# Preparation phase of layer 0: the bias-added node features move from a GpSimd add in SBUF to TensorE accumulation in PSUM, with the VectorE steps reordered

A Trainium2 kernel in raw Bass, reviewed for correctness before it was run.

## The reference

~~~python
import numpy as np
import jax
import jax.numpy as jnp
def _softmax(x, axis=-1):
    return jax.nn.softmax(x, axis=axis)
def _gelu(x):
    return jax.nn.gelu(x, approximate=True)
def _silu(x):
    return jax.nn.silu(x)
def _sigmoid(x):
    return jax.nn.sigmoid(x)
def _layernorm(x, axis=-1, eps=1e-05):
    m = jnp.mean(x, axis=axis, keepdims=True)
    v = jnp.var(x, axis=axis, keepdims=True)
    return (x - m) / jnp.sqrt(v + eps)
def _scatter_add(tgt, idx, src, axis=0):
    return tgt.at[idx].add(src)
def _segment_sum(src, seg, n):
    return jax.ops.segment_sum(src, seg, n)
kernel_name = 'mk_gnn_preln_d2_gnn_r8_046941'
def setup_inputs(seed: int=0):
    np.random.seed(seed)
    _w = jnp.asarray
    def _rec_inputs():
        import jax
        import jax.numpy as jnp
        _gk = jax.random.key(seed)
        x = -0.0002117 + 1 * jax.random.normal(jax.random.fold_in(_gk, 1), (6250, 256), jnp.float32)
        src = jax.random.randint(jax.random.fold_in(_gk, 2), (100000,), 0, 6250, jnp.int32)
        dst = jax.random.randint(jax.random.fold_in(_gk, 3), (100000,), 0, 6250, jnp.int32)
        _o = jnp.argsort(dst, stable=True)
        src = src[_o]
        dst = dst[_o]
        edge_attr_64 = 0.000279952 + 1.00013 * jax.random.normal(jax.random.fold_in(_gk, 11), (100000, 64), jnp.float32)
        return (x, src, dst, edge_attr_64)
    x, src, dst, edge_attr_64 = _rec_inputs()
    def _L0_gnn_setup():
        import jax, jax.numpy as jnp
        import numpy as np
        N = 12500
        E = 40000
        CIN = 256
        EDIM = 64
        EEMB = 256
        H = 1024
        LN_EPS = 1e-05
        def _ln(x, g, b):
            m = jnp.mean(x, axis=-1, keepdims=True)
            v = jnp.var(x, axis=-1, keepdims=True)
            return (x - m) * jax.lax.rsqrt(v + LN_EPS) * g + b
        key = jax.random.key(seed)
        ks = jax.random.split(key, 16)
        def w(k, i, o):
            return (jax.random.normal(k, (i, o), jnp.float32) / np.sqrt(i)).astype(jnp.float32)
        return {'x': jax.random.normal(ks[0], (N, CIN), jnp.float32), 'edge_index': jax.random.randint(ks[1], (2, E), 0, N, dtype=jnp.int64), 'edge_attr': jax.random.normal(ks[2], (E, EDIM), jnp.float32), 'eps': jnp.float32(0.0), 'ee_w1': w(ks[3], EDIM, EEMB), 'ee_b1': jnp.zeros((EEMB,), jnp.float32), 'ee_w2': w(ks[4], EEMB, CIN), 'ee_b2': jnp.zeros((CIN,), jnp.float32), 'w1': w(ks[5], CIN, H), 'b1': jnp.zeros((H,), jnp.float32), 'g1': jnp.ones((H,), jnp.float32), 'be1': jnp.zeros((H,), jnp.float32), 'w2': w(ks[6], H, H), 'b2': jnp.zeros((H,), jnp.float32), 'g2': jnp.ones((H,), jnp.float32), 'be2': jnp.zeros((H,), jnp.float32), 'w3': w(ks[7], H, CIN), 'b3': jnp.zeros((CIN,), jnp.float32), 'bn_g': jnp.ones((CIN,), jnp.float32), 'bn_b': jnp.zeros((CIN,), jnp.float32)}
    _L0_gnn_all = _L0_gnn_setup()
    _L0_gnn_in = {k: v for k, v in _L0_gnn_all.items() if k in ('eps', 'ee_w1', 'ee_b1', 'ee_w2', 'ee_b2', 'w1', 'b1', 'g1', 'be1', 'w2', 'b2', 'g2', 'be2', 'w3', 'b3', 'bn_g', 'bn_b')}
    del _L0_gnn_all
    def _L1_gnn_setup():
        import jax, jax.numpy as jnp
        import numpy as np
        N = 6250
        E = 100000
        F_IN = 256
        K = 8
        F_OUT = 32
        NEG_SLOPE = 0.2
        key = jax.random.key(seed)
        k1, k2, k3, k4, k5, k6 = jax.random.split(key, 6)
        x = jax.random.normal(k1, (N, F_IN), dtype=jnp.float32)
        edge_index = jax.random.randint(k2, (2, E), 0, N, dtype=jnp.int64)
        W = jax.random.normal(k3, (F_IN, K * F_OUT), dtype=jnp.float32) * (2.0 / (F_IN + K * F_OUT)) ** 0.5
        b = jax.random.uniform(k4, (K * F_OUT,), dtype=jnp.float32)
        a_src = jax.random.normal(k5, (1, K, F_OUT), dtype=jnp.float32) * (2.0 / (K * F_OUT + 1)) ** 0.5
        a_trg = jax.random.normal(k6, (1, K, F_OUT), dtype=jnp.float32) * (2.0 / (K * F_OUT + 1)) ** 0.5
        return {'x': x, 'edge_index': edge_index, 'W': W, 'b': b, 'a_src': a_src, 'a_trg': a_trg}
    _L1_gnn_all = _L1_gnn_setup()
    _L1_gnn_in = {k: v for k, v in _L1_gnn_all.items() if k in ('W', 'b', 'a_src', 'a_trg')}
    del _L1_gnn_all
    return {'x': x, 'src': src, 'dst': dst, 'edge_attr_64': edge_attr_64, 'L0_gnn_eps': _L0_gnn_in['eps'], 'L0_gnn_ee_w1': _L0_gnn_in['ee_w1'], 'L0_gnn_ee_b1': _L0_gnn_in['ee_b1'], 'L0_gnn_ee_w2': _L0_gnn_in['ee_w2'], 'L0_gnn_ee_b2': _L0_gnn_in['ee_b2'], 'L0_gnn_w1': _L0_gnn_in['w1'], 'L0_gnn_b1': _L0_gnn_in['b1'], 'L0_gnn_g1': _L0_gnn_in['g1'], 'L0_gnn_be1': _L0_gnn_in['be1'], 'L0_gnn_w2': _L0_gnn_in['w2'], 'L0_gnn_b2': _L0_gnn_in['b2'], 'L0_gnn_g2': _L0_gnn_in['g2'], 'L0_gnn_be2': _L0_gnn_in['be2'], 'L0_gnn_w3': _L0_gnn_in['w3'], 'L0_gnn_b3': _L0_gnn_in['b3'], 'L0_gnn_bn_g': _L0_gnn_in['bn_g'], 'L0_gnn_bn_b': _L0_gnn_in['bn_b'], 'L1_gnn_W': _L1_gnn_in['W'], 'L1_gnn_b': _L1_gnn_in['b'], 'L1_gnn_a_src': _L1_gnn_in['a_src'], 'L1_gnn_a_trg': _L1_gnn_in['a_trg']}
def reference(x, src, dst, edge_attr_64, L0_gnn_eps, L0_gnn_ee_w1, L0_gnn_ee_b1, L0_gnn_ee_w2, L0_gnn_ee_b2, L0_gnn_w1, L0_gnn_b1, L0_gnn_g1, L0_gnn_be1, L0_gnn_w2, L0_gnn_b2, L0_gnn_g2, L0_gnn_be2, L0_gnn_w3, L0_gnn_b3, L0_gnn_bn_g, L0_gnn_bn_b, L1_gnn_W, L1_gnn_b, L1_gnn_a_src, L1_gnn_a_trg):
    import jax
    import jax.numpy as jnp
    def _L0_gnn_ref(x, edge_index, edge_attr, eps, ee_w1, ee_b1, ee_w2, ee_b2, w1, b1, g1, be1, w2, b2, g2, be2, w3, b3, bn_g, bn_b):
        import jax, jax.numpy as jnp
        import numpy as np
        N = 12500
        E = 40000
        CIN = 256
        EDIM = 64
        EEMB = 256
        H = 1024
        LN_EPS = 1e-05
        def _ln(x, g, b):
            m = jnp.mean(x, axis=-1, keepdims=True)
            v = jnp.var(x, axis=-1, keepdims=True)
            return (x - m) * jax.lax.rsqrt(v + LN_EPS) * g + b
        n = x.shape[0]
        sl = jnp.arange(n, dtype=edge_index.dtype)
        ei = jnp.concatenate([edge_index, jnp.stack([sl, sl], axis=0)], axis=1)
        ea = jnp.concatenate([edge_attr, jnp.zeros((n, edge_attr.shape[1]), edge_attr.dtype)], axis=0)
        src, dst = (ei[0], ei[1])
        e = jax.nn.relu(ea @ ee_w1 + ee_b1) @ ee_w2 + ee_b2
        msg = x[src] + e
        agg = jax.ops.segment_sum(msg, dst, num_segments=n)
        h = (1.0 + eps) * x + agg
        h = jax.nn.relu(_ln(h @ w1 + b1, g1, be1))
        h = jax.nn.relu(_ln(h @ w2 + b2, g2, be2))
        y = h @ w3 + b3
        out = x + y
        out = _ln(out, bn_g, bn_b)
        return jax.nn.relu(out)
    def _L1_gnn_ref(x, edge_index, W, b, a_src, a_trg):
        import jax, jax.numpy as jnp
        import numpy as np
        N = 6250
        E = 100000
        F_IN = 256
        K = 8
        F_OUT = 32
        NEG_SLOPE = 0.2
        n = x.shape[0]
        loops = jnp.arange(n, dtype=edge_index.dtype)
        src = jnp.concatenate([edge_index[0], loops])
        trg = jnp.concatenate([edge_index[1], loops])
        h_prime = (x @ W + b).reshape(n, K, F_OUT)
        h_src = jnp.sum(h_prime * a_src, axis=2)
        h_trg = jnp.sum(h_prime * a_trg, axis=2)
        e = h_src[src] + h_trg[trg]
        e = jax.nn.leaky_relu(e, negative_slope=NEG_SLOPE)
        e = e - jnp.max(e)
        exp_e = jnp.exp(e)
        denom = jax.ops.segment_sum(exp_e, trg, num_segments=n)
        alpha = exp_e / (denom[trg] + 1e-10)
        msg = h_prime[src] * alpha[:, :, None]
        out = jax.ops.segment_sum(msg, trg, num_segments=n)
        return out.reshape(n, K * F_OUT)
    edge_index = jnp.stack([src, dst])
    h = jnp.maximum(_layernorm(x, axis=-1), 0.0)
    x = x + _L0_gnn_ref(h, edge_index, edge_attr_64, L0_gnn_eps, L0_gnn_ee_w1, L0_gnn_ee_b1, L0_gnn_ee_w2, L0_gnn_ee_b2, L0_gnn_w1, L0_gnn_b1, L0_gnn_g1, L0_gnn_be1, L0_gnn_w2, L0_gnn_b2, L0_gnn_g2, L0_gnn_be2, L0_gnn_w3, L0_gnn_b3, L0_gnn_bn_g, L0_gnn_bn_b)
    h = jnp.maximum(_layernorm(x, axis=-1), 0.0)
    x = x + _L1_gnn_ref(h, edge_index, L1_gnn_W, L1_gnn_b, L1_gnn_a_src, L1_gnn_a_trg)
    return x
_drawn_inputs = setup_inputs
def setup_inputs(seed=0):
    import zlib
    import numpy as np
    out = dict(_drawn_inputs(seed))
    spreads = {'L0_gnn_ee_b1': (0.0, 0.322),
     'L0_gnn_ee_b2': (0.0, 0.1),
     'L0_gnn_b1': (0.0, 2.0),
     'L0_gnn_g1': (1.0, 0.2),
     'L0_gnn_be1': (0.0, 0.285),
     'L0_gnn_b2': (0.0, 0.1),
     'L0_gnn_g2': (1.0, 0.2),
     'L0_gnn_be2': (0.0, 0.27),
     'L0_gnn_b3': (0.0, 0.1),
     'L0_gnn_bn_g': (1.0, 0.2),
     'L0_gnn_bn_b': (0.0, 0.1)}
    factors = {'L1_gnn_a_trg': 23.262, 'L1_gnn_a_src': 3.138}
    for name, (base, spread) in spreads.items():
        noise = np.random.default_rng([zlib.crc32(name.encode()), seed]).standard_normal(out[name].shape)
        drawn = base * np.exp(spread * noise) if base else spread * noise
        out[name] = jnp.asarray(drawn.astype(out[name].dtype))
    for name, factor in factors.items():
        out[name] = (out[name] * factor).astype(out[name].dtype)
    return out
~~~

## The kernel before

This version passed the check below.

Parts that the change does not touch are left out, as marked.

~~~python
from contextlib import ExitStack
import concourse.bass as bass
from concourse import mybir
F32, F16, I32, I16 = mybir.dt.float32, mybir.dt.float16, mybir.dt.int32, mybir.dt.int16
BF16 = mybir.dt.bfloat16
ALU = mybir.AluOpType
ACT = mybir.ActivationFunctionType
AX = mybir.AxisListType.X
PE, DVE = mybir.EngineType.PE, mybir.EngineType.DVE
P = 128
N, D, E, ED, H = 6250, 256, 100000, 64, 1024
TN = 125
NT = N // TN
CB = 4
BE = CB * P
RING = 4
NB = -(-E // (BE * RING)) * RING
NBP = NB + RING
NCH = NBP * CB
KH, KD = H // P, D // P
HEADS, HD = 8, 32
TW = D + HEADS
AW = D + 2 * HEADS
LN_EPS = 1e-5
SLOPE = 0.2
GUARD = 1e-10
WS = 64.0
PG = 5
WROWS = KD + KH + KH * D // H
FAR = -1.0e30
CAP = 87.0
def build(nc, t, out):
    with ExitStack() as ctx:
        keep = Memory(nc, ctx)
        dram = {
            "tab0": nc.dram_tensor("tab0_scratch", (N, 2 * D), F16, kind="Internal").ap(),
            "tab1": nc.dram_tensor("tab1_scratch", (N, TW), F32, kind="Internal").ap(),
            "x1": nc.dram_tensor("x1_scratch", (N, D), F32, kind="Internal").ap(),
            "sched": nc.dram_tensor("sched_scratch", (2, NBP + 4), I32, kind="Internal").ap(),
            "spans": nc.dram_tensor("spans_scratch", (NBP + 4, 2), I32, kind="Internal").ap(),
        }
        sb = {"cols_in": keep.sem("cols_in")}
        for name, shape, dt in [
            ("acc", [P, NT, 2 * D], F32),
            ("ident", [P, P], F32), ("iota16", [P, TN], F16),
            ("negbase", [P, NT], F32), ("nodeid", [P, NT], F32),
            ("st", [P, NT, 2 * HEADS], F32),
            ("lneps", [P, 1], F32), ("rstd0", [P, NT], F32), ("nmr0", [P, NT], F32),
            ("srcs", [P, NCH], I32),
        ]:
            sb[name] = keep.sb(name, shape, dt)
        with ExitStack() as first:
            layer0 = Memory(nc, first)
            for name, shape, dt in [
                ("w", [P, WROWS, 2, H], F16),
            ]:
                sb[name] = layer0.sb(name, shape, dt)
            with ExitStack() as edge_mlp:
                for name, shape, dt in [("ewa", [P, D], F16), ("ewb", [ED + 2, D], F16), ("dsts", [P, NCH + CB], F32)]:
                    sb[name] = Memory(nc, edge_mlp).sb(name, shape, dt)
                stale = prepare(nc, t, dram, sb)
                edges0(nc, t, dram, sb)
            nodes(nc, t, dram, sb, stale)
        maxima, selfmax, ctrg, x1_tail = edges1(nc, t, dram, sb, keep)
        finish(nc, t, dram, sb, maxima, selfmax, ctrg, x1_tail, out)
class Memory:
    def __init__(self, nc, ctx):
        self.nc, self.ctx, self.sems = nc, ctx, []
    def sb(self, name, shape, dt):
        return self.ctx.enter_context(self.nc.sbuf_tensor(name, shape, dt))
    def ps(self, name, shape, dt=F32):
        return self.ctx.enter_context(self.nc.psum_tensor(name, shape, dt))
    def sem(self, name):
        self.sems.append(self.ctx.enter_context(self.nc.semaphore(name)))
        return self.sems[-1]
def prepare(nc, t, dram, sb):
    with ExitStack() as ctx:
        m = Memory(nc, ctx)
        acc, rstd, nmr = sb["acc"], sb["rstd0"], sb["nmr0"]
        CH = NT // PG
        HALF = 112
        icol = m.sb("icol", [P, P], I32)
        idiag = m.sb("idiag", [P, P], I32)
        ineg = m.sb("ineg", [P, NT], I32)
        inode = m.sb("inode", [P, NT], I32)
        ithr = m.sb("ithr", [P, NT - 1], I32)
        thr = m.sb("thr", [P, NT - 1], F32)
        b2bc = m.sb("p_b2bc", [TN, D], F32)
        eps1 = m.sb("eps1", [P, 1], F32)
        er = m.sb("er", [P, D], F32)
        ebr = m.sb("ebr", [ED + 2, D], F32)
        ebh = m.sb("ebh", [ED + 2, D], F16)
        stat = m.sb("stat", [TN, NT, 6], F32)
        mv = m.sb("mv", [TN, NT, 2], F32)
        ht = m.sb("ht", [TN, 2, PG, D], F32)
        tb = m.sb("tb", [TN, 2, PG, 2 * D], F16)
        half = NBP // 2
        drow = m.sb("drow", [half, 2, BE], I32)
        ext = m.sb("ext", [half, 4], F32)
        cmp_ = m.sb("cmp_", [half, 4, NT - 1], F32)
        tile = m.sb("tile", [half, 4], F32)
        sched_sb = m.sb("sched_sb", [half, 2, 2], I32)
        spans_sb = m.sb("spans_sb", [half, 2, 2], I32)
        ld_x = [m.sem(f"ld_x{c}") for c in range(CH)]
        ld_small, ld_dst, cols_in = m.sem("ld_small"), m.sem("ld_dst"), sb["cols_in"]
        iotas = m.sem("iotas")
        consts = m.sem("consts")
        eb_split, ewb_done = m.sem("eb_split"), m.sem("ewb_done")
        var_ready, sd_ready, coef_ready = m.sem("var_ready"), m.sem("sd_ready"), m.sem("coef_ready")
        norm_ready, t_ready, hi_ready = m.sem("norm_ready"), m.sem("t_ready"), m.sem("hi_ready")
        tb_ready, t_free = m.sem("tb_ready"), m.sem("t_free")
        tb_stored = [m.sem(f"tb_stored{s}") for s in range(2)]
        dve_chain = m.sem("p_dve_chain")
        sched_ready, stored = m.sem("sched_ready"), m.sem("p_stored")
        x_v = t["x"].rearrange("(t p) c -> p t c", p=TN)
        tb_v = dram["tab0"].rearrange("(t p) c -> p t c", p=TN)
        splits = (slice(0, HALF), slice(HALF, TN))
        def tiles(c):
            return slice(c * PG, (c + 1) * PG)
        block = ctx.enter_context(nc.Block())
        @block.sync
        def _(sp):
            sp.dma_start(drow[:], t["dst_flat"].rearrange("(p j e) -> p j e", p=half, j=2)).then_inc(ld_dst, 16)
            for c in range(CH):
                for rows in splits:
                    sp.dma_start(acc[rows, tiles(c), 0:D], x_v[rows, tiles(c), :]).then_inc(ld_x[c], 16)
            sp.dma_start(sb["srcs"][:], t["src_cols"]).then_inc(stored, 16)
            sp.wait_ge(sched_ready, 1)
            sp.sem_inc(sched_ready, -1)
            sp.dma_start(dram["spans"][1:NBP + 1].rearrange("(p j) c -> p (j c)", j=2), spans_sb[:].rearrange("p j c -> p (j c)")).then_inc(stored, 16)
            sp.dma_start(dram["spans"][0:1], spans_sb[0:1, 0, :]).then_inc(stored, 16)
            for p in range(2):
                line = dram["sched"][p]
                sp.dma_start(line[1:NBP + 1].rearrange("(p j) -> p j", j=2), sched_sb[:, p, :]).then_inc(stored, 16)
                sp.dma_start(line[0:1].unsqueeze(0), sched_sb[0:1, p, 0:1]).then_inc(stored, 16)
            for c in range(CH):
                sp.wait_ge(tb_ready, c + 1)
                for rows in splits:
                    sp.dma_start(tb_v[rows, tiles(c), :], tb[rows, c % 2]).then_inc(tb_stored[c % 2], 16)
            sp.wait_ge(stored, 112)
            for s in range(2):
                sp.wait_ge(tb_stored[s], 32 * (CH // 2))
        @block.gpsimd
        def _(pool):
            pool.iota(icol[:], [[1, P]], base=0, channel_multiplier=0).then_inc(iotas, 1)
            pool.iota(idiag[:], [[1, P]], base=0, channel_multiplier=-1).then_inc(iotas, 1)
            pool.iota(ineg[:], [[-TN, NT]], base=0, channel_multiplier=0).then_inc(iotas, 1)
            pool.iota(inode[:], [[TN, NT]], base=0, channel_multiplier=1).then_inc(iotas, 1)
            pool.iota(ithr[:], [[TN, NT - 1]], base=TN, channel_multiplier=0).then_inc(iotas, 1)
            pool.dma_start(sb["dsts"][:], t["dst_cols"]).then_inc(cols_in, 16)
            pool.memset(acc[:, 0:NT // 2, D:2 * D], 0.0)
            pool.wait_ge(ld_small, 16 * 6)
            for c in range(CH):
                pool.wait_ge(norm_ready, c + 1)
                if c >= 2:
                    pool.wait_ge(t_free, c - 1)
                pool.tensor_tensor(ht[:, c % 2], acc[0:TN, tiles(c), 0:D], b2bc[:].unsqueeze(1).broadcast_to([TN, PG, D]),
                                   ALU.add).then_inc(t_ready, 1)
            pool.wait_ge(cols_in, 16)
        @block.scalar
        def _(act):
            act.dma_start(b2bc[:], t["L0_gnn_ee_b2"].partition_broadcast(TN)).then_inc(ld_small, 16)
            act.dma_start(er[0:ED, :], t["L0_gnn_ee_w1"]).then_inc(ld_small, 16)
            act.dma_start(er[ED:2 * ED, :], t["L0_gnn_ee_w1"]).then_inc(ld_small, 16)
            act.dma_start(ebr[0:ED, :], t["L0_gnn_ee_w1"]).then_inc(ld_small, 16)
            act.dma_start(ebr[ED:ED + 2, :], t["L0_gnn_ee_b1"].partition_broadcast(2)).then_inc(ld_small, 16)
            act.dma_start(eps1[:], t["L0_gnn_eps"].partition_broadcast(P)).then_inc(ld_small, 16)
            def deviation(c):
                act.wait_ge(var_ready, c + 1)
                act.activation(rstd[0:TN, tiles(c)], mv[:, tiles(c), 1], ACT.Sqrt, bias=sb["lneps"][0:TN, :]).then_inc(sd_ready, 1)
            def normalised(c):
                act.wait_ge(coef_ready, c + 1)
                for k in range(c * PG, (c + 1) * PG):
                    h = acc[0:TN, k, 0:D]
                    ins = act.activation(h, h, ACT.Relu, bias=nmr[0:TN, k:k + 1], scale=rstd[0:TN, k:k + 1])
                ins.then_inc(norm_ready, 1)
            def high(c):
                act.wait_ge(t_ready, c + 1)
                if c >= 2:
                    act.wait_ge(tb_stored[c % 2], 32 * (c // 2))
                act.activation(tb[:, c % 2, :, 0:D], ht[:, c % 2], ACT.Copy).then_inc(hi_ready, 1)
            act.wait_ge(consts, 1)
            act.activation(acc[:, NT // 2:NT, D:2 * D], sb["lneps"][:].unsqueeze(2).broadcast_to([P, NT - NT // 2, D]), ACT.Copy, scale=0.0)
            for c in range(CH + 2):
                if c >= 2:
                    high(c - 2)
                if c < CH:
                    deviation(c)
                    normalised(c)
            act.wait_ge(eb_split, 1)
            act.sem_inc(eb_split, -1)
            act.dma_start(sb["ewb"][ED:ED + 1, :], ebh[ED:ED + 1, :]).then_inc(ewb_done, 16)
            act.wait_ge(ewb_done, 16)
        @block.vector
        def _(dve):
            def settled(ins):
                ins.then_inc(dve_chain, 1)
                dve.wait_ge(dve_chain, 1)
                dve.sem_inc(dve_chain, -1)
            settled(dve.memset(sb["lneps"][:], LN_EPS))
            dve.sem_inc(consts, 1)
            dve.wait_ge(iotas, 5)
            settled(dve.tensor_copy(sb["iota16"][:], icol[:, 0:TN]))
            settled(dve.tensor_copy(sb["negbase"][:], ineg[:]))
            settled(dve.tensor_copy(sb["nodeid"][:], inode[:]))
            settled(dve.tensor_copy(thr[:], ithr[:]))
            settled(dve.tensor_scalar(sb["ident"][:], idiag[:], 0.0, None, ALU.is_equal))
            def stats(c):
                dve.wait_ge(ld_x[c], 32)
                for k in range(c * PG, (c + 1) * PG):
                    ins = dve.bn_stats(stat[:, k, :], acc[0:TN, k, 0:D])
                settled(ins)
                for k in range(c * PG, (c + 1) * PG):
                    ins = dve.bn_aggr(mv[:, k, :], stat[:, k, :])
                ins.then_inc(var_ready, 1)
            def coefficients(c):
                dve.wait_ge(sd_ready, c + 1)
                settled(dve.reciprocal(rstd[0:TN, tiles(c)], rstd[0:TN, tiles(c)]))
                dve.scalar_tensor_tensor(out=nmr[0:TN, tiles(c)], in0=mv[:, tiles(c), 0], scalar=-1.0, in1=rstd[0:TN, tiles(c)],
                                         op0=ALU.mult, op1=ALU.mult).then_inc(coef_ready, 1)
            def own(c):
                h = acc[0:TN, tiles(c), 0:D]
                dve.wait_ge(t_ready, c + 1)
                settled(dve.scalar_tensor_tensor(out=h, in0=h, scalar=eps1[0:TN, :], in1=ht[:, c % 2], op0=ALU.mult, op1=ALU.add))
            def low(c):
                dve.wait_ge(hi_ready, c + 1)
                settled(dve.tensor_tensor(tb[:, c % 2, :, D:2 * D], ht[:, c % 2], tb[:, c % 2, :, 0:D], ALU.subtract))
                dve.sem_inc(tb_ready, 1)
                dve.sem_inc(t_free, 1)
            dve.wait_ge(ld_dst, 16)
            for j in range(2):
                settled(dve.tensor_reduce(ext[:, j:j + 1], drow[:, j, :], AX, ALU.min))
                settled(dve.tensor_reduce(ext[:, 2 + j:3 + j], drow[:, j, :], AX, ALU.max))
            dve.wait_ge(ld_small, 16 * 6)
            settled(dve.tensor_scalar(eps1[:], eps1[:], 1.0, None, ALU.add))
            settled(dve.tensor_copy(sb["ewa"][:], er[:]))
            settled(dve.tensor_copy(ebh[:], ebr[:]))
            settled(dve.tensor_tensor(sb["ewb"][:], ebr[:], ebh[:], ALU.subtract))
            dve.sem_inc(eb_split, 1)
            stats(0)
            coefficients(0)
            settled(dve.tensor_tensor(cmp_[:], ext[:].unsqueeze(2).broadcast_to([half, 4, NT - 1]),
                                      thr[0:half, :].unsqueeze(1).broadcast_to([half, 4, NT - 1]), ALU.is_ge))
            settled(dve.tensor_reduce(tile[:], cmp_[:], AX, ALU.add))
            settled(dve.tensor_copy(sched_sb[:, 0, :], tile[:, 0:2]))
            settled(dve.tensor_scalar(sched_sb[:, 1, :], tile[:, 2:4], 1.0, None, ALU.add))
            dve.tensor_copy(spans_sb[:], sched_sb[:].rearrange("p c j -> p j c")).then_inc(sched_ready, 1)
            for c in range(CH + 2):
                if c >= 2:
                    low(c - 2)
                if 1 <= c < CH:
                    own(c - 1)
                if c + 1 < CH:
                    stats(c + 1)
                    coefficients(c + 1)
            own(CH - 1)
    return range(m.sems[0].num, m.sems[-1].num + 1)
def one_hot16(dve, out, iota_ps, dsts, negbase, b, tile):
    at = dsts[:, bass.ds(CB * (b + 1), CB)].unsqueeze(2).broadcast_to([P, CB, TN])
    return dve.scalar_tensor_tensor(out=out, in0=at, scalar=negbase[:, bass.ds(tile, 1)],
                                    in1=iota_ps.unsqueeze(1).broadcast_to([P, CB, TN]),
                                    op0=ALU.add, op1=ALU.is_equal)
def tiles_of(nc, engine, table, b, n):
    why = "the schedule counts the tile bounds that a dst has passed: 0 to NT - 1, and one more for ends"
    both = []
    for part, least in ((0, 0), (1, 1)):
        _, v = nc.values_load_multi_w_load_instructions(
            table[0:1, part, bass.ds(b + 1, n)], engines=[engine], min_val=least, max_val=NT - 1 + part,
            skip_runtime_bounds_check_because=why)
        both.append(v)
    return list(zip(*both))
def edges0(nc, t, dram, sb):
    with ExitStack() as ctx:
        m = Memory(nc, ctx)
        acc, iota16, negbase, ewa, ewb = sb["acc"], sb["iota16"], sb["negbase"], sb["ewa"], sb["ewb"]
        srcs = sb["srcs"]
        dsts = sb["dsts"]
        DEEP = 6
        FULL, REST = divmod(NB, DEEP)
        table = sb["st"][0:1].rearrange("p t c -> p (t c)")[:, 0:2 * (NBP + 4)].bitcast(I32).rearrange("p (c n) -> p c n", c=2)
        rows = m.sb("rows", [P, DEEP, CB, 2 * D], F16)
        ea = m.sb("ea", [P, 2, BE], F32)
        eab = m.sb("eab", [P, 2, BE], F16)
        eah = m.sb("eah", [ED + 2, 2, BE], F16)
        rh = m.sb("rh", [P, 2, CB, D], F16)
        rl = m.sb("rl", [P, 2, CB, D], F16)
        hot = m.sb("hot", [P, 3, CB, TN], F16)
        w = sb["w"]
        centred = m.sb("centred", [P, H], F32)
        wsum = m.sb("wsum", [P, 1], F32)
        wneg = m.sb("wneg", [P, 1], F32)
        wmean = m.sb("wmean", [P, WROWS], F32)
        TURNS = (NB // RING - 1) // WROWS
        assert 1 + WROWS * TURNS == NB // RING
        mlp_ps = m.ps("mlp_ps", [P, 2, CB, D])
        sum_ps = m.ps("sum_ps", [TN, 3, 2 * D])
        iota_ps = m.ps("e_iota_ps", [P, TN])[:]
        ld_tab = m.sem("ld_tab")
        rows_ready = [m.sem(f"rows_ready{s}") for s in range(DEEP)]
        ea_ready = [m.sem(f"ea_ready{s}") for s in range(2)]
        ea_free = m.sem("ea_free")
# ... lines 302 to 322 left out
        lines = m.sem("e_lines")
        block = ctx.enter_context(nc.Block())
        @block.sync
        def _(sp):
            sp.dma_start(table[:, :, 0:NBP + 1], dram["sched"][:, 0:NBP + 1].unsqueeze(0)).then_inc(ld_tab, 16)
            def load(b, s):
                eb = t["edge_t"][bass.ds(b, 1)].rearrange("a d e -> (a d) e")
# ... lines 330 to 350 left out
            with sp.Fori(NB // RING - TURNS, NB // RING) as i:
                turn(i)
        @block.gpsimd
        def _(pool):
            pool.memset(eah[ED:ED + 2, :, :], 1.0).then_inc(ones_ready, 1)
            for b in range(NB):
                if b >= DEEP:
                    pool.wait_ge(rows_free, b - DEEP + 1)
                for k in range(CB):
# ... lines 360 to 363 left out
                    ).then_inc(rows_ready[b % DEEP], 16)
        @block.scalar
        def _(act):
            def high_parts(s):
# ... lines 368 to 394 left out
            with act.Fori(0, WROWS) as r:
                with act.Fori(0, TURNS):
                    turn()
                row(r)
        @block.tensor
        def _(pe):
            def edge_mlp(s):
# ... lines 402 to 404 left out
                for k in range(CB):
                    e = slice(k * P, (k + 1) * P)
                    pe.matmul(mlp_ps[:, s, k, :], eab[:, s, e], ewa[:], start=True, stop=False)
                    ins = pe.matmul(mlp_ps[:, s, k, :], eah[:, s, e], ewb[:], start=False, stop=True)
                ins.then_inc(mlp_done, 1)
            def sums(out, h, ring, s):
                for k in range(CB):
                    lhs = hot[:, h, k, :]
                    pe.matmul(out[:, 0:D], lhs, rows[:, ring, k, 0:D], start=(k == 0), stop=False, skip_group_check=True)
                    pe.matmul(out[:, 0:D], lhs, rows[:, ring, k, D:2 * D], start=False, stop=False, skip_group_check=True)
                    pe.matmul(out[:, D:2 * D], lhs, rh[:, s, k, :], start=False, stop=False, skip_group_check=True)
                    ins = pe.matmul(out[:, D:2 * D], lhs, rl[:, s, k, :], start=False, stop=(k == CB - 1), skip_group_check=True)
                return ins
            pe.wait_ge(ld_tab, 16)
            pe.wait_ge(ones_ready, 1)
            pe.sem_inc(ones_ready, -1)
            edge_mlp(0)
            def body(tiles, i, u):
                s = u % 2
                edge_mlp(1 - s)
                lo, end = tiles[u]
                pe.wait_ge(hot_ready, 1)
                pe.sem_inc(hot_ready, -1)
# ... lines 428 to 436 left out
            with pe.Fori(0, FULL) as i:
                tiles = tiles_of(nc, PE, table, DEEP * i, DEEP)
                for u in range(DEEP):
                    body(tiles, i, u)
            tiles = tiles_of(nc, PE, table, DEEP * FULL, REST)
            for u in range(REST):
                body(tiles, FULL, u)
        @block.vector
        def _(dve):
            def low_parts(s):
# ... lines 447 to 449 left out
            def add(s, lo):
# ... lines 451 to 453 left out
                dve.sem_inc(sum_done, -1)
                a = acc[0:TN, bass.ds(lo, 1), :].rearrange("p a c -> p (a c)")
                dve.tensor_tensor(a, a, sum_ps[:, s, :], ALU.add).then_inc(chain_sem, 1)
            def used():
# ... lines 458 to 461 left out
            def add_extra(x):
                dve.wait_ge(xsum_done, 1)
                dve.sem_inc(xsum_done, -1)
                ax = acc[0:TN, bass.ds(x, 1), :].rearrange("p a c -> p (a c)")
                dve.tensor_tensor(ax, ax, sum_ps[:, 2, :], ALU.add).then_inc(x_chain, 1)
                dve.wait_ge(x_chain, 1)
# ... lines 468 to 504 left out
            def turn(i):
                tiles = tiles_of(nc, DVE, table, RING * i - 1, RING + 2)
                for u in range(RING):
                    b, s = RING * i + u, u % 2
                    if u or not isinstance(i, int):
                        advance(b, s, *tiles[u], tiles[u + 2][0])
                    else:
                        low_parts(1 - s)
                        low_activations(s)
                        main_hot(b + 1, 1 - s, tiles[u + 2][0])
            def row_mean(r):
                dve.wait_ge(w_loaded, 16)
# ... lines 517 to 541 left out
def nodes(nc, t, dram, sb, stale):
    with ExitStack() as ctx:
        m = Memory(nc, ctx)
        acc, ident, lneps, rstd0, nmr0 = sb["acc"], sb["ident"], sb["lneps"], sb["rstd0"], sb["nmr0"]
        w2e = m.sb("w2e", [P, KD, D], F32)
        ones = m.sb("ones", [P, P], F32)
# ... lines 548 to 585 left out
        spare = m.sb("n_spare", [1, 1], F32)
        z_ps = [m.ps(f"z{j}_ps", [P, 2, 512]) for j in (1, 2)]
        tv_ps = m.ps("tv_ps", [P, 3, TN])
        hv_ps = m.ps("hv_ps", [P, 3, TN])
        y_ps = m.ps("y_ps", [P, D])
        gp_ps = m.ps("gp_ps", [P, 512])
        t_ps, h_ps, v_ps = tv_ps[:, 0:KD, :], hv_ps[:, 0:KD, :], [hv_ps[:, KD, :], tv_ps[:, KD, :]]
        g_ps = gp_ps[:, 0:KD * TN].rearrange("p (k n) -> p k n", n=TN)
# ... lines 594 to 640 left out
        def has(i, back, ahead=0):
            return not isinstance(i, int) or 0 <= i + ahead - back < NT
        block = ctx.enter_context(nc.Block())
        @block.sync
        def _(sp):
            sp.dma_start(w2e[:], t["L0_gnn_ee_w2"].rearrange("(k p) n -> p k n", p=P)).then_inc(ld_w2e, 16)
# ... lines 647 to 664 left out
            sp.wait_ge(prow_stored, 16)
        @block.gpsimd
        def _(pool):
            def turnable(i, p):
                pool.tensor_copy(ur[:, p, :], acc[0:TN, bass.ds(i, 1), :].rearrange("p a c -> p (a c)")).then_inc(ur_ready, 1)
            turnable(0, 0)
            turnable(1, 1)
# ... lines 672 to 683 left out
            def body(i, p):
# ... lines 685 to 689 left out
                if has(i, 0):
                    pool.tensor_copy(acc[0:TN, bass.ds(i, 1), 0:TW].rearrange("p a c -> p (a c)"), zero[0:TN, :].broadcast_to([TN, TW]))
                if has(i, 0):
                    folded(0)
# ... lines 694 to 707 left out
            pool.sem_clear(stale)
        @block.tensor
        def _(pe):
            def turn(i, p):
                pe.wait_ge(ur_ready, 1)
                pe.sem_inc(ur_ready, -1)
                for k in range(KD):
                    ins = pe.transpose(t_ps[:, k, :], ur[:, p, D + k * P:D + (k + 1) * P], ident[0:TN, 0:TN])
                ins.then_inc(t_done, 1)
            def products(out, hi, lo, whi, wlo, n, ks=None, rows=False):
                for k in ks or range(n):
                    for q, (x_, w_) in enumerate(((hi, whi), (lo, whi), (hi, wlo))):
# ... lines 720 to 736 left out
            def output(ks):
                return products(y_ps[0:TN, 0:D], lambda k: ah[1][:, 0, k, :], lambda k: al[1][:, 0, k, :],
                                lambda k: w3(k, 0), lambda k: w3(k, 1), KH, ks, rows=True)
            def variance(j):
                pe.wait_ge(ssq_ready[j], 1)
                pe.sem_inc(ssq_ready[j], -1)
                pe.matmul(v_ps[j], ones[:], ssq[j], start=True, stop=True).then_inc(var_done[j], 1)
            pe.sem_inc(y_free, 1)
            pe.sem_inc(p_free, 1)
            FIRST = 3
            def make_h(i, p):
                pe.wait_ge(v1_read, 1)
                pe.sem_inc(v1_read, -1)
                for j in range(KD):
                    f = slice(j * P, (j + 1) * P)
                    pe.matmul(h_ps[:, j, :], w2e[:, 0, f], rt[:, 0, :], start=True, stop=False)
                    own = pe.matmul(h_ps[:, j, :], ur[:, p, f], ident[0:TN, 0:TN], start=False, stop=False)
                    if j == KD - 1:
                        own.then_inc(ur_free, 1)
                    ins = pe.matmul(h_ps[:, j, :], w2e[:, 1, f], rt[:, 1, :], start=False, stop=True)
                ins.then_inc(h_done, 1)
            def bias_sums():
                pe.wait_ge(ld_cols, 16)
                pe.wait_ge(ones_ready, 1)
                pe.matmul(y_ps[:, 0:KH], ones[:], cols["b1"][:], start=True, stop=True)
                pe.matmul(y_ps[:, KH:2 * KH], ones[:], cols["b2"][:], start=True, stop=True).then_inc(csum_done, 1)
            def scores():
                pe.wait_ge(ld_att, 32)
# ... lines 765 to 780 left out
            def body(i, p):
# ... lines 782 to 795 left out
                if has(i, 4):
# ... lines 797 to 800 left out
                    for k in range(KD):
                        ins = pe.transpose(g_ps[:, k, :], h2[:, k * P:(k + 1) * P], ident[0:TN, 0:TN])
                    ins.then_inc(g_done, 1)
                if has(i, 1):
# ... lines 805 to 813 left out
                if has(i, 4):
                    pe.wait_ge(h2_split, 1)
                    pe.sem_inc(h2_split, -1)
                    products(p_ps, lambda k: h2h[:, k, :], lambda k: h2l[:, k, :],
                             lambda k: waug16[:, k, 0, :], lambda k: waug16[:, k, 1, :], KD, rows=True).then_inc(p_done, 1)
                if has(i, 2):
                    pe.wait_ge(a_split[1], 1)
# ... lines 821 to 832 left out
            bodies(pe, body)
        @block.scalar
        def _(act):
            act.dma_start(pack[:], t["cols_pack"]).then_inc(ld_cols, 16)
# ... lines 837 to 921 left out
            bodies(act, body)
        @block.vector
        def _(dve):
            def settled(ins):
# ... lines 926 to 945 left out
            def score_parts():
# ... lines 947 to 949 left out
                for c in range(2):
                    dve.tensor_tensor(att[:, :, c * HEADS:(c + 1) * HEADS], head[:],
                                      acol[:, c, :].unsqueeze(2).broadcast_to([P, KD, HEADS]), ALU.mult)
                settled(dve.tensor_copy(bcb, bcol[:].unsqueeze(2).broadcast_to([P, KD, TN])))
                dve.sem_inc(att_ready, 1)
            def scores_kept():
# ... lines 956 to 979 left out
            def scaled(j):
                dve.wait_ge(rstd_ready, 1)
                dve.sem_inc(rstd_ready, -1)
                dve.tensor_tensor(z[j][:], z[j][:], rstd[j][:].unsqueeze(1).broadcast_to([P, KH, TN]), ALU.mult).then_inc(zn_ready[j], 1)
            def low(j, slot):
                dve.wait_ge(ah_ready[j], 1)
# ... lines 986 to 1096 left out
def edges1(nc, t, dram, sb, keep):
# ... lines 1098 to 1101 left out
    with ExitStack() as ctx:
        m = Memory(nc, ctx)
        acc, iota16, negbase, nodeid, ident, st = (
            sb["acc"], sb["iota16"], sb["negbase"], sb["nodeid"], sb["ident"], sb["st"])
        KT = TN + 1
        TC = 2 * HEADS
        PAIR = RING // 2
        DEEP = 2 * RING
# ... lines 1110 to 1131 left out
        spare = m.sb("a_spare", [1, 1], F32)
        ht_ps = [m.ps(f"ht{s}_ps", [P, CB, TC]) for s in range(2)]
        used_ps = m.ps("a_used_ps", [1, 1])
        sum_ps = [m.ps(f"sum{s}_ps", [TN, TW]) for s in range(3)]
        p_ps = m.ps("p_ps", [P, CB, HEADS])
        iota_ps = m.ps("iota_ps", [P, TN])
        ld_dst, ld_tab = m.sem("a_ld_dst"), m.sem("a_ld_tab")
        ld_x1 = m.sem("ld_x1")
# ... lines 1140 to 1160 left out
        LAST = NB // RING - 1
# ... lines 1162 to 1171 left out
        def await_(eng, sem, i, u, k=0, n=1):
# ... lines 1173 to 1175 left out
            else:
                eng.wait_ge(sem, n * u + k + 1)
                if (u, k) == (RING - 1, n - 1):
                    eng.sem_inc(sem, -n * RING)
        block = ctx.enter_context(nc.Block())
        @block.sync
        def _(sp):
            dst_rows = t["dst_flat"].rearrange("(b r e) -> b (r e)", r=PAIR, e=BE)
            def load(pair, h):
                sp.dma_start(dstb[:, h * PAIR:(h + 1) * PAIR, :].rearrange("p r e -> p (r e)"),
                             dst_rows[bass.ds(pair, 1)].broadcast_to([P, PAIR * BE])).then_inc(dstb_ready[h], 16)
            load(0, 0)
            sp.dma_start(table[:, 0:NBP + 1, :], dram["spans"][0:NBP + 1, :].unsqueeze(0)).then_inc(ld_tab, 16)
            load(1, 1)
            x1_v, fits = dram["x1"].rearrange("(t p) c -> p t c", p=TN), 2 * D - TW
            tab_v = dram["tab1"].rearrange("(t p) c -> p t c", p=TN)
            def load_x1(tiles):
                sp.dma_start(acc[0:TN, tiles, TW:2 * D], x1_v[:, tiles, 0:fits]).then_inc(ld_x1, 16)
                sp.dma_start(x1_tail[:, tiles, :], x1_v[:, tiles, fits:D]).then_inc(ld_x1, 16)
            def load_self(tile):
                sp.dma_start(hs[:], tab_v[:, bass.ds(tile, 1), 0:D].rearrange("p a c -> p (a c)")).then_inc(hs_ready, 16)
# ... lines 1197 to 1210 left out
            sp.wait_ge(ld_x1, 32 * (LAST + 2))
        @block.gpsimd
        def _(pool):
            for b in range(NB):
# ... lines 1215 to 1218 left out
                for k in range(CB):
# ... lines 1220 to 1223 left out
                    ).then_inc(rows_ready[b % DEEP], 16)
        @block.scalar
        def _(act):
            act.activation(tiny[:], sb["lneps"][0:1, :], ACT.Exp)
# ... lines 1228 to 1258 left out
            rounds(act, body)
        @block.tensor
        def _(pe):
            def targets(out, h, tile, first):
                for k in range(CB):
                    lhs = hot_t[0:KT, h, k * P:(k + 1) * P]
                    for q in range(3):
                        ins = pe.matmul(out[:, k, :], lhs, trg[0:KT, q, bass.ds(tile, 1), :].rearrange("p a c -> p (a c)"),
                                        start=(first and k == 0 and q == 0), stop=(q == 2), skip_group_check=True)
                return ins
            def other_targets(out, lo, end):
                with pe.If(end > lo + 1):
                    with pe.Fori(lo + 1, end) as x:
                        pe.wait_ge(xhot_t_ready, 1)
                        pe.sem_inc(xhot_t_ready, -1)
                        targets(out, RING, x, False).then_inc(xhot_t_free, 1)
            def sums(out, h, row):
                for k in range(CB):
# ... lines 1277 to 1284 left out
            def prepared(s, row, lo, end):
                targets(ht_ps[s], row, lo, True)
                other_targets(ht_ps[s], lo, end)
                pe.matmul(used_ps[:], ident[:, 0:1], ident[:, 0:1], start=True, stop=True).then_inc(ht_done, 1)
            pe.wait_ge(smax_in, 1)
            pe.sem_inc(smax_in, -1)
            pe.transpose(sum_ps[0][0:HEADS, 0:TN], part[:], ident[0:TN, 0:TN]).then_inc(smax_turned, 1)
            pe.wait_ge(diag_ready, 1)
            pe.sem_inc(diag_ready, -1)
            pe.matmul(sum_ps[1][:, 0:HEADS], ones[:, 0:TN], diag[:], start=True, stop=True).then_inc(smax_done, 1)
            pe.wait_ge(ld_tab, 16)
            pe.wait_ge(trg_ready, 1)
# ... lines 1297 to 1327 left out
            other_sums((NB - 1) % RING, *spans_of(nc, PE, table, NB - 1, 1)[0])
        @block.vector
        def _(dve):
            def settled(ins):
# ... lines 1332 to 1507 left out
def finish(nc, t, dram, sb, maxima, selfmax, ctrg, x1_tail, out):
    with ExitStack() as ctx:
# ... lines 1510 to 1517 left out
        FB = 5
# ... lines 1519 to 1522 left out
        ON_ACT = (3, 6, 9)
# ... lines 1524 to 1528 left out
        HALF = 112
        block = ctx.enter_context(nc.Block())
        @block.sync
        def _(sp):
            out_v = out.rearrange("(t p) c -> p t c", p=TN)
            for i in range(steps):
                tiles = slice(i * FB, (i + 1) * FB)
                sp.wait_ge(out_ready, i + 1)
                for rows in (slice(0, HALF), slice(HALF, TN)):
                    sp.dma_start(out_v[rows, tiles, :], acc[rows, tiles, 0:D]).then_inc(out_stored, 16)
            sp.wait_ge(out_stored, 32 * steps)
        @block.scalar
# ... lines 1541 to 1552 left out
        def _(pe):
            pe.wait_ge(mx_ready, 1)
            pe.sem_inc(mx_ready, -1)
            pe.transpose(turn_ps[:], mx[:], ident[:]).then_inc(turned, 1)
            pe.wait_ge(mrow_ready, 1)
            pe.sem_inc(mrow_ready, -1)
            pe.matmul(top_ps[:], ones[:], mrow[:], start=True, stop=True).then_inc(top_done, 1)
        @block.vector
        def _(dve):
# ... lines 1562 to 1584 left out
            for i in range(steps):
# ... lines 1586 to 1592 left out
                dve.tensor_tensor(a[:, :, 0:fits], a[:, :, 0:fits], acc[0:TN, tiles, TW:2 * D], ALU.add)
                dve.tensor_tensor(a[:, :, fits:D], a[:, :, fits:D], x1_tail[:, tiles, :], ALU.add).then_inc(out_ready, 1)
_PLAIN = ["x", "L0_gnn_eps", "L0_gnn_ee_w1", "L0_gnn_ee_b1", "L0_gnn_ee_w2", "L0_gnn_ee_b2", "L1_gnn_W"]
_COLS = ["L0_gnn_b1", "L0_gnn_g1", "L0_gnn_be1", "L0_gnn_b2", "L0_gnn_g2", "L0_gnn_be2",
         "L1_gnn_a_src", "L1_gnn_a_trg", "L1_gnn_b", "L0_gnn_ee_b1"]
_ROWS = ["L0_gnn_b3", "L0_gnn_bn_g", "L0_gnn_bn_b", "L1_gnn_b"]
def kernel(**inputs):
# ... lines 1600 to 1619 left out
    t = {n: nc.dram_tensor(n, v.shape, mybir.dt.from_np(v.dtype), kind="ExternalInput").ap() for n, v in a.items()}
    out = nc.dram_tensor("out", (N, D), F32, kind="ExternalOutput").ap()
# ... lines 1622 to 1625 left out
~~~

## The change

The preparation block needs h + b2 for every node tile, both for the fp16 high/low gather table and for the self-loop term. This version takes that add off GpSimd and gives it to the otherwise idle TensorE. An fp32 identity matmul copies the normalised tile into PSUM, and a one-row matmul adds the bias to it. `ht` becomes a two-slot PSUM buffer padded to whole banks. The self-loop update `own` now follows `low` for the same chunk, so ScalarE and VectorE never read one slot together, and a slot is freed after `own`.

~~~diff
--- before.py
+++ after.py
@@ -91,9 +91,10 @@
         ebr = m.sb("ebr", [ED + 2, D], F32)
         ebh = m.sb("ebh", [ED + 2, D], F16)
         stat = m.sb("stat", [TN, NT, 6], F32)
         mv = m.sb("mv", [TN, NT, 2], F32)
-        ht = m.sb("ht", [TN, 2, PG, D], F32)
+        ht = m.ps("ht_ps", [TN, 2, 6, D])[:, :, 0:PG, :]
+        row1 = m.sb("row1", [1, TN], F32)
         tb = m.sb("tb", [TN, 2, PG, 2 * D], F16)
         half = NBP // 2
         drow = m.sb("drow", [half, 2, BE], I32)
         ext = m.sb("ext", [half, 4], F32)
@@ -103,9 +104,9 @@
         spans_sb = m.sb("spans_sb", [half, 2, 2], I32)
         ld_x = [m.sem(f"ld_x{c}") for c in range(CH)]
         ld_small, ld_dst, cols_in = m.sem("ld_small"), m.sem("ld_dst"), sb["cols_in"]
         iotas = m.sem("iotas")
-        consts = m.sem("consts")
+        consts, ident_ready = m.sem("consts"), m.sem("ident_ready")
         eb_split, ewb_done = m.sem("eb_split"), m.sem("ewb_done")
         var_ready, sd_ready, coef_ready = m.sem("var_ready"), m.sem("sd_ready"), m.sem("coef_ready")
         norm_ready, t_ready, hi_ready = m.sem("norm_ready"), m.sem("t_ready"), m.sem("hi_ready")
         tb_ready, t_free = m.sem("tb_ready"), m.sem("t_free")
@@ -148,16 +149,22 @@
             pool.iota(inode[:], [[TN, NT]], base=0, channel_multiplier=1).then_inc(iotas, 1)
             pool.iota(ithr[:], [[TN, NT - 1]], base=TN, channel_multiplier=0).then_inc(iotas, 1)
             pool.dma_start(sb["dsts"][:], t["dst_cols"]).then_inc(cols_in, 16)
             pool.memset(acc[:, 0:NT // 2, D:2 * D], 0.0)
-            pool.wait_ge(ld_small, 16 * 6)
+            pool.wait_ge(cols_in, 16)
+        @block.tensor
+        def _(pe):
+            pe.wait_ge(ident_ready, 1)
+            pe.wait_ge(ld_small, 16 * 6)
             for c in range(CH):
-                pool.wait_ge(norm_ready, c + 1)
+                pe.wait_ge(norm_ready, c + 1)
                 if c >= 2:
-                    pool.wait_ge(t_free, c - 1)
-                pool.tensor_tensor(ht[:, c % 2], acc[0:TN, tiles(c), 0:D], b2bc[:].unsqueeze(1).broadcast_to([TN, PG, D]),
-                                   ALU.add).then_inc(t_ready, 1)
-            pool.wait_ge(cols_in, 16)
+                    pe.wait_ge(t_free, c - 1)
+                for k in range(PG):
+                    out = ht[:, c % 2, k, :]
+                    pe.matmul(out, sb["ident"][0:TN, 0:TN], acc[0:TN, c * PG + k, 0:D], start=True, stop=False)
+                    ins = pe.matmul(out, row1[:], b2bc[0:1, :], start=False, stop=True)
+                ins.then_inc(t_ready, 1)
         @block.scalar
         def _(act):
             act.dma_start(b2bc[:], t["L0_gnn_ee_b2"].partition_broadcast(TN)).then_inc(ld_small, 16)
             act.dma_start(er[0:ED, :], t["L0_gnn_ee_w1"]).then_inc(ld_small, 16)
@@ -203,9 +210,11 @@
             settled(dve.tensor_copy(sb["iota16"][:], icol[:, 0:TN]))
             settled(dve.tensor_copy(sb["negbase"][:], ineg[:]))
             settled(dve.tensor_copy(sb["nodeid"][:], inode[:]))
             settled(dve.tensor_copy(thr[:], ithr[:]))
+            dve.memset(row1[:], 1.0)
             settled(dve.tensor_scalar(sb["ident"][:], idiag[:], 0.0, None, ALU.is_equal))
+            dve.sem_inc(ident_ready, 1)
             def stats(c):
                 dve.wait_ge(ld_x[c], 32)
                 for k in range(c * PG, (c + 1) * PG):
                     ins = dve.bn_stats(stat[:, k, :], acc[0:TN, k, 0:D])
@@ -219,15 +228,14 @@
                 dve.scalar_tensor_tensor(out=nmr[0:TN, tiles(c)], in0=mv[:, tiles(c), 0], scalar=-1.0, in1=rstd[0:TN, tiles(c)],
                                          op0=ALU.mult, op1=ALU.mult).then_inc(coef_ready, 1)
             def own(c):
                 h = acc[0:TN, tiles(c), 0:D]
-                dve.wait_ge(t_ready, c + 1)
                 settled(dve.scalar_tensor_tensor(out=h, in0=h, scalar=eps1[0:TN, :], in1=ht[:, c % 2], op0=ALU.mult, op1=ALU.add))
+                dve.sem_inc(t_free, 1)
             def low(c):
                 dve.wait_ge(hi_ready, c + 1)
                 settled(dve.tensor_tensor(tb[:, c % 2, :, D:2 * D], ht[:, c % 2], tb[:, c % 2, :, 0:D], ALU.subtract))
                 dve.sem_inc(tb_ready, 1)
-                dve.sem_inc(t_free, 1)
             dve.wait_ge(ld_dst, 16)
             for j in range(2):
                 settled(dve.tensor_reduce(ext[:, j:j + 1], drow[:, j, :], AX, ALU.min))
                 settled(dve.tensor_reduce(ext[:, 2 + j:3 + j], drow[:, j, :], AX, ALU.max))
@@ -247,14 +255,12 @@
             dve.tensor_copy(spans_sb[:], sched_sb[:].rearrange("p c j -> p j c")).then_inc(sched_ready, 1)
             for c in range(CH + 2):
                 if c >= 2:
                     low(c - 2)
-                if 1 <= c < CH:
-                    own(c - 1)
+                    own(c - 2)
                 if c + 1 < CH:
                     stats(c + 1)
                     coefficients(c + 1)
-            own(CH - 1)
     return range(m.sems[0].num, m.sems[-1].num + 1)
 def one_hot16(dve, out, iota_ps, dsts, negbase, b, tile):
     at = dsts[:, bass.ds(CB * (b + 1), CB)].unsqueeze(2).broadcast_to([P, CB, TN])
     return dve.scalar_tensor_tensor(out=out, in0=at, scalar=negbase[:, bass.ds(tile, 1)],
~~~

## The check

The check is the build for the chip, then a run in the instruction-level simulator with its race detector on. The run must end, and the outputs must be finite and agree with the reference within bounds. The ways it can end:

A. it passes
B. a data race: two accesses to the same memory (SBUF, PSUM or DRAM) that nothing orders, a PSUM bank conflict among them
C. a semaphore race: a wait that different increments can meet, or an increment or clear that is not ordered with a wait and can change what the wait sees
D. deadlock or hang: instructions wait on each other for ever, whether the build finds the cycle, the simulator stops, or the run times out
E. NaN or inf turns up in an output or on the way
F. wrong values: finite, but they differ from the reference by more than the check allows
G. a read of memory that was never written or still holds another tile's data, or an access out of bounds
H. the build refuses the kernel: no space, an operand or instruction that the hardware rules do not allow, or a check of the builder such as low-precision accumulation
I. the chip stops the program with an error

## The review, before the run

Sizes used below: NT = 50, PG = 5, CH = 10.

**PSUM space and banks.** `ht_ps` is [125, 2, 6, 256] fp32, which is 12 KiB or six of the eight banks. It is the only PSUM tensor alive in `prepare`. A slot is 6 × 1 KiB, exactly three banks, so slot 0 takes banks 0–2 and slot 1 takes banks 3–5. The sixth row is padding that no one reads. TensorE filling one slot never shares a bank with readers of the other.

**Accumulation groups.** Rows k = 0 and 1 share a bank, as do 2 and 3. Each group is a `start=True, stop=False` matmul followed at once by `start=False, stop=True`. The next `start=True` clears only written-bits of a closed group and leaves its data. `edges0` already does this with `mlp_ps[:, s, k, :]` at the same width.

**Slot reuse.**
- TensorE waits `t_free >= c - 1` from c = 2.
- `own(c)` now gives the only increment, after `settled`, so that value means `own(c-2)` has finished.
- `own(c-2)` follows `low(c-2)`, which waited on `hi_ready`, so ScalarE's read has also ended.
- There are ten increments, and the largest wait is 8.

**ScalarE against VectorE in one bank.** `high(c)` finishes before `low(c)` passes `hi_ready >= c + 1`, and `own(c)` comes after that. The old position of `own(c-1)` could have run beside `high` on the same banks; the reorder removes this.

**Dropped wait in `own`.** `t_ready` is still implied: last matmul → `t_ready` → `high` → `hi_ready` → `low` → `own`. TensorE's read of `acc` therefore precedes `own`'s overwrite. `norm_ready` orders ScalarE's write before TensorE's read.

**Deadlock.**
- VectorE trip c calls `coefficients(c+1)`, which needs ScalarE trip c+1.
- That trip first runs `high(c-1)`, which needs TensorE chunk c-1.
- Chunk c-1 needs `own(c-3)`, from VectorE trip c-1, which is already past.
- `high(c-1)` also needs the store of chunk c-3, released by `low(c-3)` in that same trip.
- The last trips, c = 10 and 11, run `low` and `own` for chunks 8 and 9, so all ten chunks are covered.

**Constants.**
- `row1` is set before the `ident` instruction on the same in-order engine. `settled` then precedes `sem_inc(ident_ready, 1)`. The code already trusts such order in the `bn_stats` loop.
- `b2bc` is covered by `ld_small >= 96`, from six DMAs.

**Semaphore leftovers.** `ident_ready` stays at 1, as `consts` does. It is allocated between the first and last of `m.sems`, so the returned range includes it for `pool.sem_clear(stale)`. One more semaphore shifts later numbers; nothing shown suggests the limit is close.

**Operands.**
- lhsT [125,125] with rhs [125,256], and lhsT [1,125] with rhs [1,256], are all fp32 from partition 0.
- VectorE has one PSUM input in both `low` and `own`. GpSimd no longer touches `ht`, as the Trainium skill's PSUM page requires.
- SBUF use falls by about 10 KiB.

**Numerics.** The identity product adds zeros only, and all 125 rows are loaded and normalised, so no NaN enters. The fp16 high/low split is unchanged. `nodes` already multiplies fp32 data by `ident`.

**Least trusted place.** `pool.memset(acc[:, 0:NT // 2, D:2 * D], 0.0)` was followed by GpSimd adds that signalled `t_ready`, and this ordered the memset before `edges0`. Now only `pool.wait_ge(cols_in, 16)` and the end of the block follow it, and `cols_in` reports a DMA rather than the memset. Safety would follow from the closing block barrier draining GpSimd. All-engine barriers are built as drain plus wait, and nothing in this block touches those columns, so it should hold. A barrier without a drain would not by itself order the memset before VectorE's `add` in `edges0`.

Chances: A 90%, B 4%, C 1%, D 1%, E 0.5%, F 1%, G 0.5%, H 1.5%, I 0.5%.

Forecast: A.

## The result

The version passed the check.

## An earlier try

An earlier version of this change failed with a data race:

~~~text
PsumBankConflict: PSUM bank conflict (core 0): Activation READ(ht_ps) and the earlier DVE READ(ht_ps) both use PSUM bank 0, partitions 0-31, and nothing orders them: the earlier instruction is DVE instruction #45 and engine Activation is only synchronized with DVE instructions through #44. Two engines may not access one 2048-byte PSUM bank within the same 32-partition quadrant at the same time, reads included and whether or not their bytes overlap (here partitions 0-124 on DVE and 0-124 on Activation): the bank is one single-ported RAM per partition and the hardware does not arbitrate. On trn2 the NEFF runs to completion and NRT reports TRAINIUM_NC_ERROR_TYPE_PSUM_COLLISION (NRT_EXEC_COMPLETED_WITH_ERR, code 1004), a colliding read can return corrupted data and a colliding Activation or DVE write is mostly dropped; measured for every pairing of a PE write, an Activation read or write and a DVE read or write in one block, clean across quadrants and across banks. Order the two with a semaphore wait, or put them on different banks. (neuron-cc's scheduler fences such pairs, in a pass concourse does not run; Tile serializes the accesses to each PSUM bank.)
[cut]
~~~

From that version to this one:

~~~diff
--- before.py
+++ after.py
@@ -223,25 +223,24 @@
                     ins = dve.bn_aggr(mv[:, k, :], stat[:, k, :])
                 ins.then_inc(var_ready, 1)
             def coefficients(c):
                 dve.wait_ge(sd_ready, c + 1)
                 settled(dve.reciprocal(rstd[0:TN, tiles(c)], rstd[0:TN, tiles(c)]))
                 dve.scalar_tensor_tensor(out=nmr[0:TN, tiles(c)], in0=mv[:, tiles(c), 0], scalar=-1.0, in1=rstd[0:TN, tiles(c)],
                                          op0=ALU.mult, op1=ALU.mult).then_inc(coef_ready, 1)
             def own(c):
                 h = acc[0:TN, tiles(c), 0:D]
-                dve.wait_ge(t_ready, c + 1)
                 settled(dve.scalar_tensor_tensor(out=h, in0=h, scalar=eps1[0:TN, :], in1=ht[:, c % 2], op0=ALU.mult, op1=ALU.add))
+                dve.sem_inc(t_free, 1)
             def low(c):
                 dve.wait_ge(hi_ready, c + 1)
                 settled(dve.tensor_tensor(tb[:, c % 2, :, D:2 * D], ht[:, c % 2], tb[:, c % 2, :, 0:D], ALU.subtract))
                 dve.sem_inc(tb_ready, 1)
-                dve.sem_inc(t_free, 1)
             dve.wait_ge(ld_dst, 16)
             for j in range(2):
                 settled(dve.tensor_reduce(ext[:, j:j + 1], drow[:, j, :], AX, ALU.min))
                 settled(dve.tensor_reduce(ext[:, 2 + j:3 + j], drow[:, j, :], AX, ALU.max))
             dve.wait_ge(ld_small, 16 * 6)
             settled(dve.tensor_scalar(eps1[:], eps1[:], 1.0, None, ALU.add))
             settled(dve.tensor_copy(sb["ewa"][:], er[:]))
             settled(dve.tensor_copy(ebh[:], ebr[:]))
             settled(dve.tensor_tensor(sb["ewb"][:], ebr[:], ebh[:], ALU.subtract))
@@ -251,24 +250,22 @@
             settled(dve.tensor_tensor(cmp_[:], ext[:].unsqueeze(2).broadcast_to([half, 4, NT - 1]),
                                       thr[0:half, :].unsqueeze(1).broadcast_to([half, 4, NT - 1]), ALU.is_ge))
             settled(dve.tensor_reduce(tile[:], cmp_[:], AX, ALU.add))
             settled(dve.tensor_copy(sched_sb[:, 0, :], tile[:, 0:2]))
             settled(dve.tensor_scalar(sched_sb[:, 1, :], tile[:, 2:4], 1.0, None, ALU.add))
             dve.tensor_copy(spans_sb[:], sched_sb[:].rearrange("p c j -> p j c")).then_inc(sched_ready, 1)
             for c in range(CH + 2):
                 if c >= 2:
                     low(c - 2)
-                if 1 <= c < CH:
-                    own(c - 1)
+                    own(c - 2)
                 if c + 1 < CH:
                     stats(c + 1)
                     coefficients(c + 1)
-            own(CH - 1)
     return range(m.sems[0].num, m.sems[-1].num + 1)
 def one_hot16(dve, out, iota_ps, dsts, negbase, b, tile):
     at = dsts[:, bass.ds(CB * (b + 1), CB)].unsqueeze(2).broadcast_to([P, CB, TN])
     return dve.scalar_tensor_tensor(out=out, in0=at, scalar=negbase[:, bass.ds(tile, 1)],
                                     in1=iota_ps.unsqueeze(1).broadcast_to([P, CB, TN]),
                                     op0=ALU.add, op1=ALU.is_equal)
 def tiles_of(nc, engine, table, b, n):
     why = "the schedule counts the tile bounds that a dst has passed: 0 to NT - 1, and one more for ends"
     both = []
~~~

## Which parts matter

Each of these was run through the same check:

- the change without its part at lines 152 to 208 (from `pool.wait_ge(ld_small, 16 * 6)`) of the kernel before: was refused by the build ("ValueError: I-126 (InstTensorTensor): outs[0], tensor 'ht_ps', is in PSUM, which the Pool engine (nc.gpsimd) cannot read or write, and the compiler refuses it. Issue this instruction on nc.vector or nc.scalar, or give it a tensor in SBUF /   line 1620, in kernel: build(nc, t, out) /   line 61, in build: stale = prepare(nc, t, dram, sb)")
- the change without its part at lines 223 to 225 (from `dve.wait_ge(t_ready, c + 1)`) of the kernel before: deadlocked ("DeadlockException: Deadlock detected! / simulate(): machine quiescent with 41 timeline(s) still parked — deadlock: /   core 0 I-153: parked on DeviceAcquire { device: Engine { engine: PE, component: WAIT_STAGE }, role: OTHER, parts: DeviceParts { mask: 65535, mode: 0 } }")

## Why

**ScalarE and VectorE reading one PSUM bank.** This was the sharpest risk, and an earlier try decides it. That try failed with a PSUM bank conflict between an Activation read of `ht_ps` and the earlier DVE instruction #45.

- VectorE's datapath instructions, without waits and semaphore steps, count as follows: 7 through `ident`, 11 through the `ext` reductions, and 15 through `ewb`. Then 25 after `stats(0)`, 27 after `coefficients(0)`, 32 through `spans_sb`, 42 after `stats(1)`, and 44 after `coefficients(1)`.
- Number 45 is therefore `own(0)`, which that try ran in trip 1.
- ScalarE's last link to VectorE before `high(0)` is `act.wait_ge(coef_ready, c + 1)` for chunk 1. That is instruction 44, as the message says.
- `own(0)` and `high(0)` both waited only on `t_ready` ≥ 1, so one increment released both.

With `ht` in SBUF those two readers were harmless. The passing version runs `own(c - 2)` directly after `low(c - 2)`, whose `dve.wait_ge(hi_ready, c + 1)` proves ScalarE's read has ended.

**Freeing a slot.** TensorE refills a slot after `pe.wait_ge(t_free, c - 1)`. Since `own` is now the last reader, `dve.sem_inc(t_free, 1)` stands after its `settled`. Leaving the increment in `low` would let TensorE write beside `own`'s read (not run).

The run without the part at lines 223 to 225 has no `t_free` increment at all, and it deadlocked. By the code:

- TensorE, at chunk 2, waits for `t_free` ≥ 1.
- VectorE has passed `low(0)` and `own(0)` in trip 2 and `low(1)` and `own(1)` in trip 3. None of them posts. It then waits in `coefficients(4)` for `sd_ready` ≥ 5.
- ScalarE, in trip 4, stands at `high(2)`, before `deviation(4)`. It waits for the `t_ready` that TensorE would post.

The message itself names a PE wait stage among 41 parked timelines. The rest is read from the code.

**The dropped `t_ready` wait.** The chain matmul, `t_ready`, `high`, `hi_ready`, `low`, `own` already orders TensorE's read of `acc` before `own` overwrites it. The deadlocked run restored the wait and lost the increment together, so it says nothing about the wait alone.

**Slots and banks.** `[TN, 2, 6, D]` makes a slot 6 KiB, or three whole banks. With five rows, slot 1 would begin at 5 KiB, inside bank 2, and filling it could collide with readers of slot 0 (not run).

**Accumulation.** Two rows share a bank, and each row's `start=True` and `stop=True` matmuls are adjacent. Issuing all the starts first would clear the written-bits of the even row beside an odd one, and its bias matmul would overwrite `h` instead of adding (not run; the Trainium skill's page "PSUM — Partial Sum Buffer" gives the rule).

**Engine choice.** With the GpSimd add left writing `ht`, the build refused the kernel because Pool cannot access PSUM.

**Not settled.** The pass shows that the race detector reported no race between the GpSimd `memset` of `acc` and its use in `edges0`. The barrier that should do this is not in the printed code. No run isolates `row1`, `ident_ready` or the fp32 identity product.

## On a chip

The pass does not show on silicon that the block's end waits for GpSimd's `memset` of `acc` to land. The Trainium skill's page "GPSIMD Engine Reference" says completion gates whatever waits on the instruction's semaphore and does not hold back the next Pool instruction, and the block-end code is not shown. How closely a real fp32 identity matmul reproduces `h` rests on nothing shown beyond the simulator's pass.

## The review in hindsight

The forecast was right. The deciding step was "The old position of `own(c-1)` could have run beside `high` on the same banks; the reorder removes this." That is the conflict the earlier try reported. The paragraph under The change names the same hazard, and the review checked it against the order of `high`, `low` and `own`.

The step "`own(c)` now gives the only increment, after `settled`" placed the only `t_free` increment in `own`. The run without that part confirms how much rests on it.

The least-trusted place, the GpSimd `memset`, was a fair pick. In `prepare`, the printed code orders it only through the end of the block, and the review said so. No real flaw in its reasoning shows up against the runs.

## What to carry to other kernels

When a buffer moves from SBUF to PSUM, check again every pair of engines that only read it: two engines' reads of one bank and quadrant can collide where nothing orders them. Round each rotating slot up to whole banks, and check that the buffer starts on a bank boundary, so that filling one slot does not touch the bank of another. When the last reader of a slot changes, move the increment that frees the slot with it, and check that exactly one such increment remains per use. Move any GpSimd instruction on that buffer to another engine, since the build refuses it.
